# A change to a kernel

A Trainium2 kernel in raw Bass. Each change is traced through the code before it is run; then its result is given, and at the end why.

## The inputs

From the reference program:

~~~python
kernel_name = 'mk_seq_preln_d1_jaxref_r8_d2c7a4'
_drawn_inputs = setup_inputs
def setup_inputs(seed: int=0):
    np.random.seed(seed)
    _w = jnp.asarray
    def _L0_attn_setup():
        import jax, jax.numpy as jnp
        import numpy as np
        key = jax.random.key(seed)
        kx, kt = jax.random.split(key)
        b, n, d = (4, 512, 128)
        x = jax.random.normal(kx, (b, n, d), dtype=jnp.float32)
        t = jax.random.normal(kt, (n, d), dtype=jnp.float32)
        return {'x': x, 't': t}
    _L0_attn_in = _L0_attn_setup()
    def _L0_ffn_setup():
        import jax, jax.numpy as jnp
        import numpy as np
        D = 128
        N_EXP = 8
        TOP_K = 1
        key = jax.random.key(seed)
        ks = jax.random.split(key, 7)
        s = 0.02
        return {'x': jax.random.normal(ks[0], (4, 256, D), jnp.float32), 'gate_w': jax.random.normal(ks[1], (D, N_EXP), jnp.float32) * s, 'gate_b': jnp.zeros((N_EXP,), jnp.float32), 'w1': jax.random.normal(ks[2], (N_EXP, D, 4 * D), jnp.float32) * s, 'b1': jnp.zeros((N_EXP, 4 * D), jnp.float32), 'w2': jax.random.normal(ks[3], (N_EXP, 4 * D, D), jnp.float32) * s, 'b2': jnp.zeros((N_EXP, D), jnp.float32)}
    _L0_ffn_in = _L0_ffn_setup()
    _d = {'L0_attn_x': _L0_attn_in['x'], 'L0_attn_t': _L0_attn_in['t'], 'L0_ffn_gate_w': _L0_ffn_in['gate_w'], 'L0_ffn_gate_b': _L0_ffn_in['gate_b'], 'L0_ffn_w1': _L0_ffn_in['w1'], 'L0_ffn_b1': _L0_ffn_in['b1'], 'L0_ffn_w2': _L0_ffn_in['w2'], 'L0_ffn_b2': _L0_ffn_in['b2']}
    _x0 = _d['L0_attn_x']
    _d['L0_attn_x'] = jax.random.normal(jax.random.fold_in(jax.random.key(seed), 1), (4, 512, 128), dtype=_x0.dtype)
    del _x0
    return _d
def setup_inputs(seed=0):
    import zlib
    import numpy as np
    out = dict(_drawn_inputs(seed))
    spreads = {'L0_ffn_gate_b': (0.0, 0.8), 'L0_ffn_b1': (0.0, 0.8), 'L0_ffn_b2': (0.0, 2.0)}
    factors = {'L0_ffn_gate_w': 8.0, 'L0_ffn_w1': 8.0, 'L0_ffn_w2': 8.0}
    for name, (base, spread) in spreads.items():
        noise = np.random.default_rng([zlib.crc32(name.encode()), seed]).standard_normal(out[name].shape)
        drawn = base * np.exp(spread * noise) if base else spread * noise
        out[name] = jnp.asarray(drawn.astype(out[name].dtype))
    for name, factor in factors.items():
        out[name] = (out[name] * factor).astype(out[name].dtype)
    return out
~~~

## The kernel

This version passes the check below.

~~~python
from contextlib import ExitStack
import concourse.bass as bass
from concourse import mybir
P = 128
ALU = mybir.AluOpType
ACT = mybir.ActivationFunctionType
F32 = mybir.dt.float32
I32 = mybir.dt.int32
U32 = mybir.dt.uint32
AX_X = mybir.AxisListType.X
B, N, D = 4, 512, 128
BLK = 2
S = N // BLK // P
KT = N // 2 // P
G = BLK * B * S
NE = 8
FF = 512
C = FF // P
TILES = G + NE - 1
EPS = 1e-5
ROW = D + 4
RSTD, NMR, WGT, TOK = D, D + 1, D + 2, D + 3
REGION = B * N + P
BLANK = NE * REGION
HG = G // BLK
CH = BLK * S
NOB = 4
WARM = 11
ON_ACT = (2, 3, 4, 4)
ON_ACT2 = 2
M_ID, M_RANK, M_ALT, M_PICK, M_CARRY = 0, P, 2 * P, 2 * P + 2, 2 * P + 2 + NE * B
M_IOTA = M_CARRY + NE * (B + 1)
M_REG = M_IOTA + TILES * NE
M_SEED = M_REG + NE
M_COLS = M_SEED + NE
def build(nc, x, taps, gate_w, gate_b, w1, b1, w2, b2, fwd, inv, misc, tok, out):
    with ExitStack() as ctx:
        def sb(name, shape, dt=F32):
            return ctx.enter_context(nc.sbuf_tensor(name, shape, dt))
        def sem(name):
            return ctx.enter_context(nc.semaphore(name))
        x_sb = sb("x_sb", [P, BLK, B, S, D])
        xn = sb("xn", [P, BLK, S, B, D])
        t_sb = sb("t_sb", [P, BLK, S, D])
        fwd_sb = sb("fwd_sb", [P, S, KT, 2, P])
        inv_sb = sb("inv_sb", [P, KT, 2, S, P])
        misc_sb = sb("misc_sb", [P, M_COLS])
        ones_sb = sb("ones_sb", [P, P])
        tok_sb = sb("tok_sb", [P, G], I32)
        gw_sb = sb("gw_sb", [P, NE])
        gb_sb = sb("gb_sb", [P, NE])
        w1_sb = sb("w1_sb", [P, NE, FF])
        w2_sb = sb("w2_sb", [P, NE, C, D])
        b1_sb = sb("b1_sb", [P, NE, C])
        b2_sb = sb("b2_sb", [P, NE, D])
        st = sb("st", [P, G, 6])
        mv = sb("mv", [P, G, 2])
        var = sb("var", [P, G])
        half = sb("half", [P, G])
        rstd = sb("rstd", [P, G])
        nmr = sb("nmr", [P, G])
        ts = sb("ts", [P, KT, BLK, 2, D])
        k0i = sb("k0i", [P, KT, 2, D])
        t_alt = sb("t_alt", [P, KT, 3, D])
        k1r = sb("k1r", [P, KT, D])
        k1i = sb("k1i", [P, KT, 2, D])
        pr = sb("pr", [P, KT, 3, 2, 2, N])
        ya = sb("ya", [P, KT, BLK, 2, N])
        rows = sb("rows", [P, G, ROW])
        xT = sb("xT", [P, G, P])
        df, ex, sc, pos = (sb(n, [P, CH, NE, B]) for n in ("df", "ex", "sc", "pos"))
        oh = sb("oh", [P, CH + 1, NE, 1 + B])
        cum = sb("cum", [P, CH, NE, 1 + B])
        m8 = sb("m8", [P, CH, 4, B])
        free = sb("free", [P, NE])
        cnt = sb("cnt", [P, NE])
        cnti = sb("cnti", [P, 2, NE], I32)
        ends = sb("ends", [P, 3, NE])
        freei = sb("freei", [P, NE], I32)
        slot = sb("slot", [P, G], U32)
        cmp = sb("cmp", [P, 3, TILES, NE])
        ecnt = sb("ecnt", [P, 2, TILES])
        eidx = sb("eidx", [P, TILES], I32)
        tfirst = sb("tfirst", [P, TILES], I32)
        blank = sb("blank", [P, ROW])
        xs = sb("xs", [P, TILES, ROW])
        xsn = sb("xsn", [P, 4, D])
        xsT = sb("xsT", [P, 4, P])
        wst = sb("wst", [P, 4, C, P])
        hT = sb("hT", [P, 2, C, P])
        yb = sb("yb", [P, 2, D])
        ob = sb("ob", [P, NOB, D])
        ib = sb("ib", [P, NOB, 1], U32)
        warm = sb("warm", [P, 2])
        ps = ctx.enter_context(nc.psum_tensor("ps", [P, 8, 512], F32))
        scratch = nc.dram_tensor("scratch", [BLANK + P, ROW], F32)
        x_in = [[sem(f"x_in{k}{h}") for h in range(2)] for k in range(BLK)]
        t_in, fwd_in, inv_in, misc_in, tok_in = (sem(n) for n in ("t_in", "fwd_in", "inv_in", "misc_in", "tok_in"))
        gate_in, w1_in, w2_in, b1_in, b2_in = (sem(n) for n in ("gate_in", "w1_in", "w2_in", "b1_in", "b2_in"))
        dve_step = sem("dve_step")
        pool_step = sem("pool_step")
        ones_set = sem("ones_set")
        half_set = sem("half_set")
        blank_set, blank_out = sem("blank_set"), sem("blank_out")
        free_row, bn_done, seeded = sem("free_row"), sem("bn_done"), sem("seeded")
        var_done, rstd_done, nmr_done = sem("var_done"), sem("rstd_done"), sem("nmr_done")
        xn_act, xn_dve = sem("xn_act"), sem("xn_dve")
        t_spec, t_copied, k0_done, alt_done, k1_done = (sem(n) for n in ("t_spec", "t_copied", "k0_done", "alt_done", "k1_done"))
        x_spec, prods, y_conv = sem("x_spec"), sem("prods"), sem("y_conv")
        y_spec = [sem(f"y_spec{kt}") for kt in range(KT)]
        sums = sem("sums")
        tok_set = sem("tok_set")
        xt_psum, xt_done, logits = sem("xt_psum"), sem("xt_done"), sem("logits")
        df_done, ex_done, oh_done, cum_done, ranked = (sem(n) for n in ("df_done", "ex_done", "oh_done", "cum_done", "ranked"))
        free_done, blanks_out, tfirst_done = sem("free_done"), sem("blanks_out"), sem("tfirst_done")
        eidx_done, slot_done, rows_out = sem("eidx_done"), sem("slot_done"), sem("rows_out")
        xs_in = [sem(f"xs_in{n}") for n in range(TILES)]
        xsn_done, xsT_psum, xsT_done = sem("xsn_done"), sem("xsT_psum"), sem("xsT_done")
        wst_done, h_psum, h_done = sem("wst_done"), sem("h_psum"), sem("h_done")
        y_psum, yb_done, o_done = sem("y_psum"), sem("yb_done"), sem("o_done")
        o_out = [sem(f"o_out{n}") for n in range(NOB)]
        xng = xn.rearrange("p k s b d -> p (k s b) d")
        ident = misc_sb[:, M_ID:M_ID + P]
        rank_w = misc_sb[:, M_RANK:M_RANK + P]
        alt, nalt = misc_sb[:, M_ALT:M_ALT + 1], misc_sb[:, M_ALT + 1:M_ALT + 2]
        pick = misc_sb[:, M_PICK:M_PICK + NE * B]
        carry = misc_sb[:, M_CARRY:M_IOTA]
        iota = misc_sb[0:1, M_IOTA:M_REG].rearrange("p (t e) -> p t e", e=NE)
        region = misc_sb[:, M_REG:M_SEED]
        seed = misc_sb[:, M_SEED:M_COLS]
        lg_ps = [ps[:, c, 0:NE * B] for c in range(CH)]
        rank_ps = [ps[:, c, NE * B:2 * NE * B] for c in range(CH)]
        free_ps = ps[:, 0, 2 * NE * B:2 * NE * B + NE]
        def x_group(g):
            k, s, b = g // HG, g // B % S, g % B
            return x_sb[:, k, b, s, :]
        def load_groups(n):
            return [n // 2 * HG + s * B + n % 2 * 2 + b for s in range(S) for b in range(2)]
        def x_normalized(eng, n):
            eng.wait_ge(xn_act, sum(ON_ACT[:n]))
            eng.wait_ge(xn_dve, sum(4 - a for a in ON_ACT[:n]))
        def halves(a, k, h):
            return a.rearrange("p (k s h b) -> p k h s b", k=BLK, s=S, h=2)[:, k, h]
        def flat(a):
            return a.rearrange("p e g -> p (e g)")
        def by_group(a):
            return a.rearrange("p e g -> p g e")
        def all_e(a):
            return a.unsqueeze(1).to_broadcast([P, NE, B])
        def blank_tails(eng, experts):
            eng.wait_ge(free_done, 1)
            for e in experts:
                r = eng.value_load(freei[0:1, e:e + 1], min_val=0, max_val=BLANK - P)
                eng.dma_start(scratch[bass.ds(r, P), :], blank[:]).then_inc(blanks_out, 16)
        block = ctx.enter_context(nc.Block())
        @block.sync
        def _(sp):
            xv = x.rearrange("b (k p s) d -> k p b (s d)", k=BLK, s=S)
            def load_x(k, h):
                sp.dma_start(x_sb[:, k, 2 * h:2 * h + 2].rearrange("p b s d -> p b (s d)"),
                             xv[k, :, 2 * h:2 * h + 2, :]).then_inc(x_in[k][h], 16)
            load_x(0, 0)
            sp.dma_start(fwd_sb.rearrange("p a b c d -> p (a b c d)"), fwd).then_inc(fwd_in, 16)
            load_x(0, 1)
            load_x(1, 0)
            load_x(1, 1)
            sp.dma_start(inv_sb.rearrange("p a b c d -> p (a b c d)"), inv).then_inc(inv_in, 16)
            sp.dma_start(tok_sb[:], tok).then_inc(tok_in, 16)
            sp.dma_start(gw_sb[:], gate_w).then_inc(gate_in, 16)
            sp.dma_start(gb_sb[0:1, :], gate_b.partition_broadcast(1)).then_inc(gate_in, 16)
            sp.dma_start(b1_sb[:], b1.rearrange("e (p c) -> p e c", c=C)).then_inc(b1_in, 16)
            sp.dma_start(b2_sb.rearrange("p e d -> p (e d)"),
                          b2.rearrange("e d -> (e d)").partition_broadcast(P)).then_inc(b2_in, 16)
            sp.dma_start(w1_sb[:], w1.rearrange("e d f -> d e f")).then_inc(w1_in, 16)
            sp.dma_start(w2_sb.rearrange("p e c d -> p e (c d)"),
                         w2.rearrange("e (p c) d -> p e (c d)", c=C)).then_inc(w2_in, 16)
            sp.wait_ge(blank_set, 2)
            sp.dma_start(scratch[BLANK:BLANK + P, :], blank[:]).then_inc(blanks_out, 16)
            blank_tails(sp, range(0, NE, 2))
            sp.wait_ge(tfirst_done, 1)
            sp.wait_ge(blanks_out, 16 * (NE + 1))
            sp.wait_ge(rows_out, 16 * G)
            for t in range(TILES):
                r = sp.value_load(tfirst[0:1, t:t + 1], min_val=0, max_val=BLANK)
                sp.dma_start(xs[:, t, :], scratch[bass.ds(r, P), :]).then_inc(xs_in[t], 16)
        @block.scalar
        def _(act):
            act.dma_start(t_sb.rearrange("p k s d -> p k (s d)"),
                          taps.rearrange("(k p s) d -> p k (s d)", k=BLK, s=S)).then_inc(t_in, 16)
            act.dma_start(misc_sb[:], misc).then_inc(misc_in, 16)
            act.wait_ge(half_set, 1)
            nc.scalar.activation(warm[:, 1:2], half[:, 0:1], ACT.Identity)
            def normalize(src, g, scale, bias):
                nc.scalar.activation(xng[:, g, :], src, ACT.Identity, bias=bias, scale=scale).then_inc(xn_act, 1)
            for n in range(2 * BLK):
                act.wait_ge(nmr_done, n + 1)
                for g in load_groups(n)[:ON_ACT[n]]:
                    normalize(x_group(g), g, rstd[:, g:g + 1], nmr[:, g:g + 1])
                if n == 1:
                    for kt in range(KT):
                        act.wait_ge(t_spec, kt + 1)
                        nc.scalar.activation(ts[:, kt].rearrange("p k r d -> p (k r d)"), ps[:, 6 + kt, :],
                                             ACT.Copy).then_inc(t_copied, 1)
                    for kt in range(KT):
                        act.wait_ge(t_copied, kt + 1)
                        nc.scalar.activation(k0i[:, kt, 0, :], ts[:, kt, 0, 1, :], ACT.Copy, scale=-1.0).then_inc(k0_done, 1)
                        nc.scalar.activation(k0i[:, kt, 1, :], ts[:, kt, 0, 1, :], ACT.Copy).then_inc(k0_done, 1)
                    act.wait_ge(misc_in, 16)
                    for kt in range(KT):
                        nc.scalar.activation(t_alt[:, kt, 0:2, :], ts[:, kt, 0], ACT.Copy, scale=alt).then_inc(alt_done, 1)
                        nc.scalar.activation(t_alt[:, kt, 2, :], ts[:, kt, 0, 0, :], ACT.Copy, scale=nalt).then_inc(alt_done, 1)
            def gate_exp(c):
                act.wait_ge(df_done, c + 1)
                nc.scalar.activation(flat(ex[:, c]), flat(df[:, c]), ACT.Exp).then_inc(ex_done, 1)
            act.wait_ge(x_spec, 3 * BLK * KT)
            for c in range(CH):
                act.wait_ge(nmr_done, 2 * BLK + c + 1)
                for g in range(B * c, B * c + ON_ACT2):
                    normalize(rows[:, g, 0:D], g, rows[:, g, RSTD:RSTD + 1], rows[:, g, NMR:NMR + 1])
                if c >= 1:
                    gate_exp(c - 1)
                act.wait_ge(xt_psum, c + 1)
                nc.scalar.activation(xT[:, B * c:B * c + B, :].rearrange("p g d -> p (g d)"),
                                     ps[:, CH + c % 2, :], ACT.Copy).then_inc(xt_done, 1)
            gate_exp(CH - 1)
            act.wait_ge(half_set, 1)
            nc.scalar.activation(warm[:, 0:1], half[:, 0:1], ACT.Gelu)
            act.wait_ge(blank_set, 2)
            blank_tails(act, range(1, NE, 2))
            act.wait_ge(b1_in, 16)
            act.wait_ge(eidx_done, 1)
            def step(t, par):
                e = act.value_load(eidx[0:1, t:t + 1], min_val=0, max_val=NE - 1)
                act.wait_ge(h_psum, t + 1)
                if t >= 2:
                    act.wait_ge(y_psum, t - 1)
                for c in range(C):
                    last = nc.scalar.activation(hT[:, par % 2, c, :], ps[:, 2 + par % 2, c * P:(c + 1) * P], ACT.Gelu,
                                                bias=b1_sb[:, bass.ds(e, 1), c])
                last.then_inc(h_done, 1)
            for t in range(TILES):
                step(t, t % 4)
        @block.gpsimd
        def _(pool):
            nc.gpsimd.memset(ones_sb[:], 1.0).then_inc(ones_set, 1)
            nc.gpsimd.memset(half[:], -0.5).then_inc(half_set, 1)
            nc.gpsimd.memset(blank[:, 0:TOK], 0.0).then_inc(blank_set, 1)
            nc.gpsimd.memset(blank.bitcast(I32)[:, TOK:TOK + 1], B * N).then_inc(blank_set, 1)
            pool.wait_ge(half_set, 1)
            def inv_sqrt(n, r, v, w, mr):
                pool.wait_ge(var_done, n + 1)
                nc.gpsimd.tensor_tensor(r, v, w, ALU.pow).then_inc(rstd_done, 1)
                pool.wait_ge(rstd_done, n + 1)
                nc.gpsimd.tensor_tensor(mr, mr, r, ALU.mult).then_inc(nmr_done, 1)
            for n in range(2 * BLK):
                inv_sqrt(n, *(halves(a, n // 2, n % 2) for a in (rstd, var, half, nmr)))
            for kt in range(KT):
                pool.wait_ge(alt_done, 2 * kt + 2)
                nc.gpsimd.tensor_tensor(k1r[:, kt, :], ts[:, kt, 1, 0, :], t_alt[:, kt, 1, :], ALU.subtract).then_inc(k1_done, 1)
                nc.gpsimd.tensor_tensor(k1i[:, kt, 0, :], t_alt[:, kt, 2, :], ts[:, kt, 1, 1, :], ALU.subtract).then_inc(k1_done, 1)
                nc.gpsimd.tensor_tensor(k1i[:, kt, 1, :], t_alt[:, kt, 0, :], ts[:, kt, 1, 1, :], ALU.add).then_inc(k1_done, 1)
            pool.wait_ge(tok_in, 16)
            nc.gpsimd.tensor_copy(rows.bitcast(I32)[:, :, TOK], tok_sb[:]).then_inc(tok_set, 1)
            for n, (kt, term) in enumerate(((0, 0), (1, 0), (0, 1), (1, 1))):
                pool.wait_ge(prods, n + 1)
                nc.gpsimd.tensor_tensor(ya[:, kt, term], pr[:, kt, term, 0], pr[:, kt, term, 1], ALU.add
                                        ).then_inc(sums if term else y_spec[kt], 1)
            pool.wait_ge(prods, 5)
            nc.gpsimd.tensor_tensor(pr[:, 0, 2, 0], pr[:, 0, 2, 0], pr[:, 0, 2, 1], ALU.add).then_inc(sums, 1)
            RSTD_AFTER = {2: 3}
            def scatter(g):
                nc.gpsimd.indirect_dma_start(
                    out=scratch.ap(), out_offset=bass.IndirectOffsetOnAxis(ap=slot[:, g:g + 1], axis=0),
                    in_=rows[:, g, :], in_offset=None).then_inc(rows_out, 16)
            pool.wait_ge(tok_set, 1)
            def inv_sqrt_x1(c):
                g0, g1 = B * c, B * c + B
                inv_sqrt(2 * BLK + c, rows[:, g0:g1, RSTD], var[:, g0:g1], half[:, g0:g1], rows[:, g0:g1, NMR])
            pool.wait_ge(sums, 3)
            nc.gpsimd.tensor_tensor(ya[:, 0, 1], ya[:, 0, 1], pr[:, 0, 2, 0], ALU.add).then_inc(y_spec[0], 1)
            inv_sqrt_x1(0)
            inv_sqrt_x1(1)
            inv_sqrt_x1(2)
            for g in range(G):
                if g % B == 0:
                    pool.wait_ge(slot_done, g // B + 1)
                if g in RSTD_AFTER:
                    inv_sqrt_x1(RSTD_AFTER[g])
                scatter(g)
            for t in range(TILES):
                pool.wait_ge(o_done, t + 1)
                nc.gpsimd.indirect_dma_start(
                    out=out, out_offset=bass.IndirectOffsetOnAxis(ap=ib[:, t % NOB, :], axis=0),
                    in_=ob[:, t % NOB, :], in_offset=None, bounds_check=B * N - 1, oob_is_err=False
                ).then_inc(o_out[t % NOB], 16)
            for n in range(NOB):
                pool.wait_ge(o_out[n], 16 * len(range(n, TILES, NOB)))
        @block.vector
        def _(dve):
            done = [0]
            def link(ins):
                done[0] += 1
                ins.then_inc(dve_step, 1)
                dve.wait_ge(dve_step, done[0])
            def bn(groups, src):
                for g in groups:
                    last = nc.vector.bn_stats(st[:, g, :], src(g))
                return last
            def aggregate(groups, pick, mr):
                for g in groups:
                    last = nc.vector.bn_aggr(mv[:, g, :], st[:, g, :])
                link(last)
                nc.vector.tensor_scalar(mr, pick(mv[:, :, 0]), -1.0, None, ALU.mult)
                nc.vector.tensor_scalar(pick(var), pick(mv[:, :, 1]), EPS, None, ALU.add).then_inc(var_done, 1)
            def normalize(g, src, r):
                nc.vector.tensor_scalar(xng[:, g, :], src, mv[:, g, 0:1], r, ALU.subtract, ALU.mult).then_inc(xn_dve, 1)
            def stats_x(n):
                dve.wait_ge(x_in[n // 2][n % 2], 16)
                link(bn(load_groups(n), x_group))
                def pick(a):
                    return halves(a, n // 2, n % 2)
                aggregate(load_groups(n), pick, pick(nmr))
            def normalize_x(n):
                dve.wait_ge(rstd_done, n + 1)
                for g in load_groups(n)[ON_ACT[n]:]:
                    normalize(g, x_group(g), rstd[:, g:g + 1])
            stats_x(0)
            normalize_x(0)
            stats_x(1)
            stats_x(2)
            normalize_x(1)
            stats_x(3)
            def times(kt, term, b0=0, b1=B):
                if term == 2:
                    spec = ps[:, 4 + 2 * kt:6 + 2 * kt, :]
                else:
                    spec = ps[:, b0 + kt, :].rearrange("p (r n) -> p r n", r=2)
                spec = spec.rearrange("p r (b d) -> p r b d", d=D)
                re = k1r[:, kt] if term == 1 else ts[:, kt, 0, 0, :]
                im = k1i[:, kt] if term == 1 else k0i[:, kt]
                to = pr[:, kt, term, :, :, b0 * D:b1 * D].rearrange("p n r (b d) -> p n r b d", d=D)
                nc.vector.tensor_tensor(to[:, 0], spec, re.unsqueeze(1).unsqueeze(1).to_broadcast([P, 2, b1 - b0, D]), ALU.mult)
                return nc.vector.tensor_tensor(to[:, 1], spec[:, ::-1], im.unsqueeze(2).to_broadcast([P, 2, b1 - b0, D]),
                                               ALU.mult)
            dve.wait_ge(k0_done, 2 * KT)
            for h in range(2):
                for kt in range(KT):
                    dve.wait_ge(x_spec, 4 * h + 2 * kt + 2)
                    last = times(kt, 0, 2 * h, 2 * h + 2)
                    if h:
                        last.then_inc(prods, 1)
            dve.wait_ge(k1_done, 3 * KT)
            for kt in range(KT):
                times(kt, 1, 0, 2)
                times(kt, 1, 2, 4).then_inc(prods, 1)
            for kt in range(KT):
                dve.wait_ge(x_spec, 10 + 2 * kt)
                times(kt, 2).then_inc(prods, 1)
            def last_spectrum():
                dve.wait_ge(prods, 6)
                link(nc.vector.tensor_tensor(pr[:, 1, 2, 0], pr[:, 1, 2, 0], pr[:, 1, 2, 1], ALU.add))
                dve.wait_ge(sums, 2)
                nc.vector.tensor_tensor(ya[:, 1, 1], ya[:, 1, 1], pr[:, 1, 2, 0], ALU.add).then_inc(y_spec[1], 1)
            def make_x1(c):
                k, s = c // S, c % S
                dve.wait_ge(y_conv, c + 1)
                link(nc.vector.tensor_tensor(rows[:, B * c:B * c + B, 0:D], x_sb[:, k, :, s, :],
                                             ps[:, c, :].rearrange("p (b d) -> p b d", d=D), ALU.add))
                bn(range(B * c, B * c + B), lambda g: rows[:, g, 0:D]).then_inc(bn_done, 1)
            def stats_x1(c):
                g0 = B * c
                dve.wait_ge(bn_done, c + 1)
                aggregate(range(g0, g0 + B), lambda a: a[:, g0:g0 + B], rows[:, g0:g0 + B, NMR])
            def normalize_x1(c):
                dve.wait_ge(rstd_done, 2 * BLK + c + 1)
                for g in range(B * c + ON_ACT2, B * c + B):
                    normalize(g, rows[:, g, 0:D], rows[:, g, RSTD:RSTD + 1])
            def choose(c):
                lg_v = lg_ps[c].rearrange("p (e g) -> p e g", g=B)
                dve.wait_ge(logits, c + 1)
                link(nc.vector.tensor_reduce(m8[:, c, 0], by_group(lg_v), AX_X, ALU.max))
                nc.vector.tensor_tensor(df[:, c], lg_v, all_e(m8[:, c, 0]), ALU.subtract).then_inc(df_done, 1)
                dve.wait_ge(df_done, c + 1)
                link(nc.vector.scalar_tensor_tensor(flat(sc[:, c]), flat(df[:, c]), 0.0, pick, ALU.is_ge, ALU.mult))
                link(nc.vector.tensor_reduce(m8[:, c, 1], by_group(sc[:, c]), AX_X, ALU.max))
                nc.vector.tensor_tensor(oh[:, c, :, 1:], sc[:, c], all_e(m8[:, c, 1]), ALU.is_equal).then_inc(oh_done, 1)
                dve.wait_ge(oh_done, c + 1)
                dve.wait_ge(seeded, c + 1)
                nc.vector.tensor_tensor_scan(flat(cum[:, c]), carry, flat(oh[:, c]), 0.0, ALU.mult, ALU.add).then_inc(cum_done, 1)
                dve.wait_ge(cum_done, c + 1)
                nc.vector.tensor_copy(oh[:, c + 1, :, 0], cum[:, c, :, B]).then_inc(seeded, 1)
            def weigh(c):
                dve.wait_ge(ex_done, c + 1)
                link(nc.vector.tensor_reduce(m8[:, c, 2], by_group(ex[:, c]), AX_X, ALU.add))
                nc.vector.reciprocal(rows[:, B * c:B * c + B, WGT], m8[:, c, 2])
            def place(c):
                dve.wait_ge(ranked, c + 1)
                link(nc.vector.tensor_tensor(pos[:, c], rank_ps[c].rearrange("p (e g) -> p e g", g=B), oh[:, c, :, 1:], ALU.mult))
                link(nc.vector.tensor_reduce(m8[:, c, 3], by_group(pos[:, c]), AX_X, ALU.add))
                nc.vector.tensor_copy(slot[:, B * c:B * c + B], m8[:, c, 3]).then_inc(slot_done, 1)
            nc.vector.tensor_copy(oh[:, 0, :, 0], seed).then_inc(seeded, 1)
            last_spectrum()
            make_x1(0)
            stats_x1(0)
            make_x1(1)
            normalize_x1(0)
            stats_x1(1)
            make_x1(2)
            normalize_x1(1)
            stats_x1(2)
            choose(0)
            normalize_x1(2)
            weigh(0)
            place(0)
            make_x1(3)
            stats_x1(3)
            choose(1)
            normalize_x1(3)
            weigh(1)
            place(1)
            choose(2)
            weigh(2)
            place(2)
            choose(3)
            weigh(3)
            place(3)
            dve.wait_ge(free_row, 1)
            link(nc.vector.tensor_copy(free[0:1, :], free_ps[0:1, :]))
            nc.vector.tensor_copy(freei[0:1, :], free[0:1, :]).then_inc(free_done, 1)
            link(nc.vector.tensor_tensor(cnt[0:1, :], free[0:1, :], region[0:1, :], ALU.subtract))
            link(nc.vector.tensor_scalar(cnti[0:1, 0], cnt[0:1, :], float(P - 1), None, ALU.add))
            link(nc.vector.tensor_scalar(cnti[0:1, 1], cnti[0:1, 0], 7, None, ALU.logical_shift_right))
            link(nc.vector.tensor_tensor_scan(ends[0:1, 0], ones_sb[0:1, 0:NE], cnti[0:1, 1], 0.0, ALU.mult, ALU.add))
            link(nc.vector.tensor_tensor(ends[0:1, 1], ends[0:1, 0], cnti[0:1, 1], ALU.subtract))
            def per_tile(a):
                return a.unsqueeze(1).to_broadcast([1, TILES, NE])
            nc.vector.tensor_tensor(cmp[0:1, 0], per_tile(ends[0:1, 0]), iota, ALU.is_le)
            nc.vector.tensor_tensor(cmp[0:1, 1], per_tile(ends[0:1, 1]), iota, ALU.is_le)
            link(nc.vector.tensor_tensor(cmp[0:1, 2], iota, per_tile(ends[0:1, 1]), ALU.subtract))
            nc.vector.tensor_reduce(ecnt[0:1, 0], cmp[0:1, 0], AX_X, ALU.add)
            nc.vector.tensor_tensor(cmp[0:1, 1], cmp[0:1, 1], cmp[0:1, 0], ALU.subtract)
            link(nc.vector.scalar_tensor_tensor(cmp[0:1, 2], cmp[0:1, 2], float(P), per_tile(region[0:1, :]),
                                                ALU.mult, ALU.add))
            link(nc.vector.scalar_tensor_tensor(cmp[0:1, 2], cmp[0:1, 2], float(-BLANK), cmp[0:1, 1], ALU.add, ALU.mult))
            nc.vector.tensor_scalar(eidx[0:1, :], ecnt[0:1, 0], float(NE - 1), None, ALU.min).then_inc(eidx_done, 1)
            link(nc.vector.tensor_reduce(ecnt[0:1, 1], cmp[0:1, 2], AX_X, ALU.add))
            nc.vector.tensor_scalar(tfirst[0:1, :], ecnt[0:1, 1], float(BLANK), None, ALU.add).then_inc(tfirst_done, 1)
            dve.wait_ge(eidx_done, 1)
            dve.wait_ge(w1_in, 16)
            dve.wait_ge(b2_in, 16)
            expert = {}
            def finish(t, par):
                e = expert.pop(t)
                dve.wait_ge(y_psum, t + 1)
                nc.vector.tensor_tensor(yb[:, par % 2, :].unsqueeze(1), ps[:, 4 + par % 2, 0:D].unsqueeze(1),
                                        b2_sb[:, bass.ds(e, 1), :], ALU.add).then_inc(yb_done, 1)
                if t >= NOB:
                    dve.wait_ge(o_out[par], (t - par) * (16 // NOB))
                nc.vector.tensor_copy(ib[:, par, :], xs.bitcast(U32)[:, t, TOK:TOK + 1])
                dve.wait_ge(yb_done, t + 1)
                nc.vector.scalar_tensor_tensor(ob[:, par, :], yb[:, par % 2, :], xs[:, t, WGT:WGT + 1], xs[:, t, 0:D],
                                               ALU.mult, ALU.add).then_inc(o_done, 1)
            def step(t, par):
                if 0 <= t + 2 < TILES:
                    u = t + 2
                    e = expert[u] = dve.value_load(eidx[0:1, u:u + 1], min_val=0, max_val=NE - 1)
                    if u >= 4:
                        dve.wait_ge(h_psum, u - 3)
                    nc.vector.tensor_copy(wst[:, (par + 2) % 4], w1_sb[:, bass.ds(e, 1), :].rearrange("p e (q c) -> p (e c) q", c=C)
                                          ).then_inc(wst_done, 1)
                if t + 3 < TILES:
                    u = t + 3
                    dve.wait_ge(xs_in[u], 16)
                    if u >= 4:
                        dve.wait_ge(xsT_psum, u - 3)
                    nc.vector.tensor_scalar(xsn[:, u % 4, :], xs[:, u, 0:D], xs[:, u, RSTD:RSTD + 1], xs[:, u, NMR:NMR + 1],
                                            ALU.mult, ALU.add).then_inc(xsn_done, 1)
                if 0 <= t + 2 < TILES:
                    dve.wait_ge(xsT_psum, t + 3)
                    nc.vector.tensor_copy(xsT[:, (par + 2) % 4, :], ps[:, par % 2, 0:P]).then_inc(xsT_done, 1)
                if t >= 1:
                    finish(t - 1, (par - 1) % 4)
            for t in range(-3, TILES + 1):
                step(t, t % 4)
        @block.tensor
        def _(pe):
            def transform(dst, kt, ri, rhs):
                for s in range(S):
                    last = nc.tensor.matmul(dst, fwd_sb[:, s, kt, ri, :], rhs[s], start=(s == 0), stop=(s == S - 1))
                return last
            pe.wait_ge(ones_set, 1)
            for _ in range(WARM):
                nc.tensor.matmul(ps[:, 0, 0:P], ones_sb[:], ones_sb[:], start=True, stop=True)
            pe.wait_ge(fwd_in, 16)
            pe.wait_ge(t_in, 16)
            for kt in range(KT):
                for k in range(BLK):
                    for ri in range(2):
                        q = (2 * k + ri) * D
                        last = transform(ps[:, 6 + kt, q:q + D], kt, ri, [t_sb[:, k, s, :] for s in range(S)])
                last.then_inc(t_spec, 1)
            for k, b0, b1 in ((0, 0, 2), (0, 2, 4), (1, 0, 4)):
                x_normalized(pe, 2 * k + b1 // 2)
                for kt in range(KT):
                    for ri in range(2):
                        if k:
                            to = ps[:, 4 + 2 * kt + ri, :]
                        else:
                            to = ps[:, b0 + kt, ri * 2 * D:(ri + 1) * 2 * D]
                        if k and kt:
                            pe.wait_ge(t_copied, ri + 1)
                        transform(to, kt, ri, [xn[:, k, s, b0:b1, :] for s in range(S)]
                                  ).then_inc(x_spec, 1)
            def inverse(c, n):
                k, s = c // S, c % S
                kt = 1 - n if k else n
                pe.wait_ge(y_spec[kt], k + 1)
                for ri in range(2):
                    last = nc.tensor.matmul(ps[:, c, :], inv_sb[:, kt, ri, s, :], ya[:, kt, k, ri, :],
                                            start=(n == 0 and ri == 0), stop=(n == 1 and ri == 1))
                if n == 1:
                    last.then_inc(y_conv, 1)
            pe.wait_ge(inv_in, 16)
            pe.wait_ge(prods, 4)
            def transposes(c):
                pe.wait_ge(xn_act, sum(ON_ACT) + ON_ACT2 * (c + 1))
                pe.wait_ge(xn_dve, G - sum(ON_ACT) + (B - ON_ACT2) * (c + 1))
                if c >= 2:
                    pe.wait_ge(xt_done, c - 1)
                for b in range(B):
                    last = nc.tensor.transpose(ps[:, CH + c % 2, b * P:(b + 1) * P], xng[:, B * c + b, :], ident)
                last.then_inc(xt_psum, 1)
            def gate_logits(c):
                lg_v = lg_ps[c].rearrange("p (e g) -> p g e", g=B)
                nc.tensor.matmul(lg_v, ones_sb[0:1, :], gb_sb[0:1, :].unsqueeze(1).to_broadcast([1, B, NE]),
                                 start=True, stop=False)
                pe.wait_ge(xt_done, c + 1)
                for b in range(B):
                    last = nc.tensor.matmul(lg_v[:, b, :], xT[:, B * c + b, :], gw_sb[:], start=False, stop=(b == B - 1))
                last.then_inc(logits, 1)
            def keep_warm(n):
                for _ in range(n):
                    nc.tensor.matmul(ps[:, 7, 0:P], ones_sb[:], ones_sb[:], start=True, stop=True)
            def ranks(c):
                rank_v = rank_ps[c].rearrange("p (e g) -> p e g", g=B)
                pe.wait_ge(oh_done, c + 1)
                nc.tensor.matmul(rank_v, rank_w, oh[:, c, :, 1:], start=True, stop=False)
                pe.wait_ge(cum_done, c + 1)
                nc.tensor.matmul(rank_v, ones_sb[:], cum[:, c, :, 1:], start=False, stop=True).then_inc(ranked, 1)
            inverse(0, 0)
            inverse(0, 1)
            inverse(1, 0)
            inverse(1, 1)
            inverse(2, 0)
            inverse(2, 1)
            pe.wait_ge(misc_in, 16)
            pe.wait_ge(gate_in, 32)
            pe.wait_ge(prods, 6)
            transposes(0)
            inverse(3, 0)
            gate_logits(0)
            inverse(3, 1)
            transposes(1)
            ranks(0)
            gate_logits(1)
            transposes(2)
            keep_warm(9)
            ranks(1)
            gate_logits(2)
            transposes(3)
            keep_warm(6)
            ranks(2)
            gate_logits(3)
            keep_warm(6)
            ranks(3)
            nc.tensor.matmul(free_ps, ones_sb[:], cum[:, CH - 1, :, B], start=True, stop=True).then_inc(free_row, 1)
            pe.wait_ge(w2_in, 16)
            pe.wait_ge(eidx_done, 1)
            pe.wait_ge(free_done, 1)
            def step(t, par):
                if t + 2 < TILES:
                    u = t + 2
                    pe.wait_ge(xsn_done, u + 1)
                    if u >= 2:
                        pe.wait_ge(xsT_done, u - 1)
                    nc.tensor.transpose(ps[:, par % 2, 0:P], xsn[:, (par + 2) % 4, :], ident).then_inc(xsT_psum, 1)
                if 0 <= t + 1 < TILES:
                    u = t + 1
                    pe.wait_ge(xsT_done, u + 1)
                    pe.wait_ge(wst_done, u + 1)
                    if u >= 2:
                        pe.wait_ge(h_done, u - 1)
                    for c in range(C):
                        last = nc.tensor.matmul(ps[:, 3 - par % 2, c * P:(c + 1) * P], wst[:, (par + 1) % 4, c, :],
                                                xsT[:, (par + 1) % 4, :], start=True, stop=True)
                    last.then_inc(h_psum, 1)
                if t >= 0:
                    e = pe.value_load(eidx[0:1, t:t + 1], min_val=0, max_val=NE - 1)
                    pe.wait_ge(h_done, t + 1)
                    if t >= 2:
                        pe.wait_ge(yb_done, t - 1)
                    for c in range(C):
                        last = nc.tensor.matmul(ps[:, 4 + par % 2, 0:D], hT[:, par % 2, c, :], w2_sb[:, bass.ds(e, 1), c, :],
                                                start=(c == 0), stop=(c == C - 1))
                    last.then_inc(y_psum, 1)
            for t in range(-2, TILES):
                step(t, t % 4)
_INS = ['L0_attn_x', 'L0_attn_t', 'L0_ffn_gate_w', 'L0_ffn_gate_b', 'L0_ffn_w1', 'L0_ffn_b1', 'L0_ffn_w2', 'L0_ffn_b2']
def _constants(np):
    L = 2 * N // BLK
    k = np.arange(L // 2)
    n = np.arange(N // BLK)
    th = 2 * np.pi * np.outer(n, k + 0.5) / L
    f = np.stack([np.cos(th), -np.sin(th)], 1)
    fwd = f.reshape(P, S, 2, KT, P).transpose(0, 1, 3, 2, 4)
    inv = (f * (2.0 / L)).reshape(P, S, 2, KT, P).transpose(4, 3, 2, 1, 0)
    misc = np.zeros((P, M_COLS))
    misc[:, M_ID:M_ID + P] = np.eye(P)
    misc[:, M_RANK:M_RANK + P] = np.triu(np.ones((P, P)), 1) - 1
    misc[:, M_ALT] = 1 - 2 * (np.arange(P) % 2)
    misc[:, M_ALT + 1] = -misc[:, M_ALT]
    misc[:, M_PICK:M_CARRY] = np.repeat(np.arange(NE, 0, -1), B)
    misc[:, M_CARRY:M_IOTA] = np.tile(np.arange(B + 1) > 0, NE)
    misc[:, M_IOTA:M_REG] = np.repeat(np.arange(TILES), NE)
    misc[:, M_REG:M_SEED] = np.arange(NE) * REGION
    misc[:, M_SEED:] = np.arange(NE) * (REGION // P)
    kk, ss, bb = np.meshgrid(np.arange(BLK), np.arange(S), np.arange(B), indexing="ij")
    tok = (bb * N + kk * (N // BLK) + ss).reshape(1, G) + S * np.arange(P)[:, None]
    return (fwd.reshape(P, -1).astype(np.float32), inv.reshape(P, -1).astype(np.float32),
            misc.astype(np.float32), tok.astype(np.int32))
def kernel(**inputs):
    import numpy as _np
    import concourse.bacc as _bacc
    from concourse import mybir as _mybir
    from concourse.bass_utils import run_bass_kernel_spmd as _run
    nc = _bacc.Bacc("TRN2", target_bir_lowering=False, num_devices=1)
    arrays, args = {}, []
    named = [(n, _np.ascontiguousarray(inputs[n])) for n in _INS]
    named += list(zip(("fwd", "inv", "misc", "tok"), map(_np.ascontiguousarray, _constants(_np))))
    for name, a in named:
        arrays[f"in_{name}_dram"] = a
        args.append(nc.dram_tensor(f"in_{name}_dram", a.shape, _mybir.dt.from_np(a.dtype), kind="ExternalInput").ap())
    out = nc.dram_tensor("out_0_dram", (B * N, D), _mybir.dt.float32, kind="ExternalOutput").ap()
    build(nc, *args, out)
    r = _run(nc, [arrays], core_ids=[0])
    return r.results[0]["out_0_dram"].reshape(B, N, D)
~~~

## The check

Each version is built for the chip and then run in the instruction-level simulator with its race detector on. The run must end, and the outputs must be finite and agree with the reference within bounds. A version can fail by a data race, a semaphore race, a deadlock, NaN or inf, wrong values, a read of memory that it has not written, or a refusal by the build. The simulator fills memory that was never written with NaN and refuses most reads of bytes that still belong to an earlier tile. The race detector takes semaphore waits and drains, with what follows from them, as order. Queue order serves between TensorE's matmuls and transposes, except in the row-tile case below; on another engine it does not order a compute instruction's write after an earlier compute instruction's read, whatever the distance. It also counts as data races, when nothing orders them, two engines on one PSUM bank and 32-partition quadrant, reads included; two matmuls from different row tiles of one tiling mode into one bank and quadrant; and two Pool instructions in which different Q7 cores both read or both write the same 16 partitions, the cores being counted from each operand's start partition. A wait on an engine's compute instruction covers its earlier compute instructions. Most reads of SBUF or PSUM bytes last written under another tensor's name are refused, padding included.

## Change 1, to the kernel above

~~~diff
--- before.py
+++ after.py
@@ -152,6 +152,13 @@
             for e in experts:
                 r = eng.value_load(freei[0:1, e:e + 1], min_val=0, max_val=BLANK - P)
                 eng.dma_start(scratch[bass.ds(r, P), :], blank[:]).then_inc(blanks_out, 16)
+        def load_tiles(eng, tiles):
+            eng.wait_ge(tfirst_done, 1)
+            eng.wait_ge(blanks_out, 16 * (NE + 1))
+            eng.wait_ge(rows_out, 16 * G)
+            for t in tiles:
+                r = eng.value_load(tfirst[0:1, t:t + 1], min_val=0, max_val=BLANK)
+                eng.dma_start(xs[:, t, :], scratch[bass.ds(r, P), :]).then_inc(xs_in[t], 16)
         block = ctx.enter_context(nc.Block())
         @block.sync
         def _(sp):
@@ -177,12 +184,7 @@
             sp.wait_ge(blank_set, 2)
             sp.dma_start(scratch[BLANK:BLANK + P, :], blank[:]).then_inc(blanks_out, 16)
             blank_tails(sp, range(0, NE, 2))
-            sp.wait_ge(tfirst_done, 1)
-            sp.wait_ge(blanks_out, 16 * (NE + 1))
-            sp.wait_ge(rows_out, 16 * G)
-            for t in range(TILES):
-                r = sp.value_load(tfirst[0:1, t:t + 1], min_val=0, max_val=BLANK)
-                sp.dma_start(xs[:, t, :], scratch[bass.ds(r, P), :]).then_inc(xs_in[t], 16)
+            load_tiles(sp, [t for t in range(TILES) if t != 1])
         @block.scalar
         def _(act):
             act.dma_start(t_sb.rearrange("p k s d -> p k (s d)"),
@@ -227,6 +229,7 @@
             nc.scalar.activation(warm[:, 0:1], half[:, 0:1], ACT.Gelu)
             act.wait_ge(blank_set, 2)
             blank_tails(act, range(1, NE, 2))
+            load_tiles(act, [1])
             act.wait_ge(b1_in, 16)
             act.wait_ge(eidx_done, 1)
             def step(t, par):
@@ -460,14 +463,17 @@
                 dve.wait_ge(yb_done, t + 1)
                 nc.vector.scalar_tensor_tensor(ob[:, par, :], yb[:, par % 2, :], xs[:, t, WGT:WGT + 1], xs[:, t, 0:D],
                                                ALU.mult, ALU.add).then_inc(o_done, 1)
+            def hold_w1(u):
+                e = expert[u] = dve.value_load(eidx[0:1, u:u + 1], min_val=0, max_val=NE - 1)
+                if u >= 4:
+                    dve.wait_ge(h_psum, u - 3)
+                nc.vector.tensor_copy(wst[:, u % 4], w1_sb[:, bass.ds(e, 1), :].rearrange("p e (q c) -> p (e c) q", c=C)
+                                      ).then_inc(wst_done, 1)
+            for u in range(3):
+                hold_w1(u)
             def step(t, par):
-                if 0 <= t + 2 < TILES:
-                    u = t + 2
-                    e = expert[u] = dve.value_load(eidx[0:1, u:u + 1], min_val=0, max_val=NE - 1)
-                    if u >= 4:
-                        dve.wait_ge(h_psum, u - 3)
-                    nc.vector.tensor_copy(wst[:, (par + 2) % 4], w1_sb[:, bass.ds(e, 1), :].rearrange("p e (q c) -> p (e c) q", c=C)
-                                          ).then_inc(wst_done, 1)
+                if t >= 0 and t + 3 < TILES:
+                    hold_w1(t + 3)
                 if t + 3 < TILES:
                     u = t + 3
                     dve.wait_ge(xs_in[u], 16)
@@ -477,6 +483,8 @@
                                             ALU.mult, ALU.add).then_inc(xsn_done, 1)
                 if 0 <= t + 2 < TILES:
                     dve.wait_ge(xsT_psum, t + 3)
+                    if t + 2 >= 4:
+                        dve.wait_ge(h_psum, t - 1)
                     nc.vector.tensor_copy(xsT[:, (par + 2) % 4, :], ps[:, par % 2, 0:P]).then_inc(xsT_done, 1)
                 if t >= 1:
                     finish(t - 1, (par - 1) % 4)
@@ -577,6 +585,8 @@
             pe.wait_ge(w2_in, 16)
             pe.wait_ge(eidx_done, 1)
             pe.wait_ge(free_done, 1)
+            pe.wait_ge(rows_out, 16 * (G - 4))
+            keep_warm(20)
             def step(t, par):
                 if t + 2 < TILES:
                     u = t + 2
~~~

### Trace

1. The diff, hunk by hunk.
 - Hunk 1 adds `load_tiles(eng, tiles)`: waits on `tfirst_done`, `blanks_out`, `rows_out`, then reads `scratch` into `xs[:, t]` with `xs_in[t]`.
 - Hunk 2: the sync queue loads every tile except 1.
 - Hunk 3: the scalar queue loads tile 1 after its blank tails.
 - Hunk 4: `hold_w1(u)` fills `wst[:, u % 4]`; u = 0, 1, 2 are filled before the loop, u = t+3 inside it.
 - Hunk 5: adds `dve.wait_ge(h_psum, t - 1)` before the `xsT` copy.
 - Hunk 6: PE gets `pe.wait_ge(rows_out, 16 * (G - 4))` and `keep_warm(20)` on bank 7.

2. Tile loads. Does every tile arrive once? TILES = 16+8-1 = 23. SP takes 0, 2..22 and ACT takes 1, each with its own `xs_in[t]` going 0 to 16. DVE waits `xs_in[u] >= 16` before it reads `xs[:, u]`. The destinations are disjoint columns of `xs`. Coverage is complete.

3. ACT's inputs to that load. `tfirst` is written by DVE and signalled with `tfirst_done`, which ACT waits on. `blanks_out` gets 1 DMA at BLANK, 4 even tails and 4 odd tails: 9 × 16 = 144 = `16 * (NE + 1)`. That is the full total, so queue mixing does not matter. `rows_out` at `16 * G` = 256 is the total of 16 scatters. All scratch writes have therefore landed before tile 1 is read.

4. Can ACT's earlier blocking close a cycle? Scatters need `slot_done` to 4 and `inv_sqrt_x1(3)`. ACT has already issued all its `normalize` calls and `gate_exp(3)` by then. `free_done` needs `free_row` from PE, which comes before PE's new wait. Nothing before `rows_out` reaches 256 needs a Gelu from ACT's `step`. No cycle.

5. `wst` slots. First trips: u = 0, 1, 2 write slots 0, 1, 2, and t = 0 writes u = 3 in slot 3. At t = 1, u = 4 overwrites slot 0, read by tile 0's h matmuls; the wait is `h_psum >= 1`, which they raise. At t = 10, u = 13 overwrites slot 1, used by tile 9; the wait is `h_psum >= 10`. Last: t = 19, u = 22, slot 2, wait 19, tile 18. The overwrites are ordered by `if u >= 4: dve.wait_ge(h_psum, u - 3)`. `wst_done` reaches u+1 in order, as PE expects.
 Before the loop, DVE has waited for `eidx_done` and `w1_in`, so the three early copies read written bytes.

6. Removing the old in-step block moved a wait that also served `xsT`. At step t, slot (t+2)%4 of `xsT` was last read by the h matmuls of tile t-2. Is that still ordered? For t = 2, tile 4 overwrites slot 0; `dve.wait_ge(h_psum, t - 1)` gives `h_psum >= 1`, which covers tile 0. For t = 20, tile 22 gives `>= 19`, which covers tile 18. The new line carries the order itself.
 `xsn[:, u % 4]` keeps `xsT_psum >= u - 3`. The `expert` entries exist for 0..22 before `finish` pops them; one more value is live at once, five in place of four.

7. Deadlock in the pipeline. At DVE step t the wait in `hold_w1(t+3)` is `h_psum >= t`, tile t-1. PE issues that in its step t-2, which needs `xsT_done >= t` and `wst_done >= t` (DVE has reached t+2 and t+3), and `h_done >= t-2`. The PE y matmul before it, tile t-3, needs `yb_done >= t-4`; DVE has finished through tile t-2. At t = 1: tile 0 needs `xsT_done 1` and `wst_done 1`, both given earlier. The new `xsT` wait is weaker still. No cycle.

8. `keep_warm(20)`: writes `ps[:, 7, 0:P]` from `ones_sb`. Bank 7's last reader is `times(1, 2)`, covered by `pe.wait_ge(prods, 6)` long before. The tail uses banks 0 and 1 (transposes), 2 and 3 (h), 4 and 5 (y). Bank 7 is PE's alone here, with each matmul a start=True group of its own.

9. PE's `rows_out` wait. The number is 16 × (16-4) = 192, while the total is 256. Which increments can meet it? Every scatter does `.then_inc(rows_out, 16)` on one semaphore, and the pool issues them without waiting for earlier ones. `scatter(12)` to `scatter(15)` wait only for `slot_done >= 4`.
 Could something keep the last four out until the first twelve land? PE arrives here after `free_done`, and DVE raises that after `place(3)`, so the fourth `slot_done` has already been given. The pool is free to issue all 16 with none confirmed complete.
 The Trainium skill's DMA page states that 16 engines finish independently, each posting its own +1, that DMAs through one queue are not ordered in completion, and that a shared semaphore can reach a partial count from a later DMA. So 192 can be made up of scatters 0..11, of 4..15, or of partial counts of all sixteen. Pool queue order is not completion order, so it gives no help.

10. Does harmless use matter? PE reads no scattered row after this wait; it serves only to time the warm-up matmuls. The values stay right, but the check also fails a wait that different increments can meet, whatever depends on it. The other DMA waits avoid this shape: `xs_in[t]` is one per tile; `o_out[par]` has just t//4 DMAs issued when DVE waits; `gate_in` 32, `blanks_out` 144 and `rows_out` 256 are totals. The 192 wait is the only partial one with several DMAs outstanding.

11. Weighing. Tile split, weight prefetch, `xsT` ordering and the bank 7 matmuls all close. The remaining fault is `pe.wait_ge(rows_out, 16 * (G - 4))`, a threshold inside a run of unordered DMA completions. It is expected to be reported as a semaphore race, with no earlier data race or hang. The remaining doubt is whether the detector accepts scatters of one queue as ordered.

Verdict before the run: it fails with a semaphore race (chance of passing: 14 in 100).

### Result

The version failed with a semaphore race.

~~~text
SemaphoreRace: PE (I-2956) waits for semaphore $153 rows_out >= 192, which can be met by Pool (I-1537) (incremented it to 16), Pool (I-1540) (incremented it to 32), Pool (I-1547) (incremented it to 48), Pool (I-1550) (incremented it to 64), Pool (I-1554) (incremented it to 80), Pool (I-1557) (incremented it to 96), Pool (I-1560) (incremented it to 112), Pool (I-1563) (incremented it to 128), Pool (I-1567) (incremented it to 144), Pool (I-1570) (incremented it to 160), Pool (I-1573) (incremented it to 176), Pool (I-1576) (incremented it to 192) and also by Pool (I-1554) (incremented it to 80), Pool (I-1557) (incremented it to 96), Pool (I-1560) (incremented it to 112), Pool (I-1563) (incremented it to 128), Pool (I-1567) (incremented it to 144), Pool (I-1570) (incremented it to 160), Pool (I-1573) (incremented it to 176), Pool (I-1576) (incremented it to 192), Pool (I-1580) (incremented i
~~~

## Trying a fix

Step 9 found this fault: PE (I-2956) waits for rows_out (semaphore $153) at 192, met by twelve Pool increments beginning at I-1537 or by a set beginning at I-1554. The printed message is cut during its second list. The full total, 256, admits no choice of scatters.

~~~diff
--- before.py
+++ after.py
@@ -586,5 +586,5 @@
             pe.wait_ge(eidx_done, 1)
             pe.wait_ge(free_done, 1)
-            pe.wait_ge(rows_out, 16 * (G - 4))
+            pe.wait_ge(rows_out, 16 * G)
             keep_warm(20)
             def step(t, par):
~~~

G = 16 scatters raise rows_out by 16 each, so 256 needs every increment, as in load_tiles. The twenty bank 7 matmuls stay before the tile loop. Pool issues all scatters without needing this stretch of PE, and SP and ACT can load meanwhile, so no cycle appears. The wst and xsT slots are covered by h_psum waits. The remaining risk is a fault in the tile split or weight prefetch that the first message hid. Chance of passing: 92 in 100.

The patched version passed the check.

The pass confirms that a wait for all 256 removes the ambiguity and leaves no reported fault in the tile split, weight prefetch or `xsT` order; no hunk was tested alone, and the patched version was not run on a chip. The patch keeps `keep_warm(20)`. It gives up the intended start of those matmuls before the last four scatters have landed. The other printed waits on shared DMA counts ask for full totals, except DVE's wait on `o_out[par]`: it asks for all the increments issued so far, and the next scatter on that semaphore is issued only after it, through `o_done`.

## Why change 1 failed

The rule comes from the message: a wait that different increments can meet is a semaphore race. Before the change PE had no wait on `rows_out`, and SP waited for the full `16 * G`.

By the code, only the checker objects. PE reads no scattered row, the wait only times warm-up matmuls into bank 7, and the loads of `xs` keep their own wait for `16 * G`. The failing version was not run on a chip.

The trace in hindsight. The verdict before the run was right. Step 9 decided it, and it holds. Step 10 correctly separated the harmless use of the wait from the checker's rule. Step 6 could have gone further: `hold_w1` already waits for `h_psum >= t` through t = 19, and its last wait, 19, also covers tile 22, so the added `xsT` wait is redundant. The result settles the doubt left in step 11: scatters issued on one Pool queue are not taken as completing in order. The patched version's pass agrees with the closures on the tile split, the `wst` prefetch and bank 7 in the simulator.

To carry over. When a change adds a wait on a semaphore shared by several DMAs, look at the increments that its threshold leaves out. The count is ambiguous if one of them is ordered neither after the wait nor after the increments counted. Issue on one queue does not give that order, and a wait that is there only for timing is held to the same rule.
